# A change to a kernel

A Trainium2 kernel in raw Bass. Each change is traced through the code before it is run; then its result is given, and at the end why.

## The inputs

The reference program's inputs, by name, type and shape:

~~~text
x: float32 [8192, 128]
adj: float32 [8192, 8192]
L0_gnn_W: float32 [128, 128]
L1_gnn_weight: float32 [128, 128]
L1_gnn_bias: float32 [128]
~~~

## The kernel

This version passes the check below. Parts that the changes do not touch are left out, as marked.

~~~python
from contextlib import ExitStack
import concourse.bass as bass
from concourse import mybir
P = 128
N = 8192
C = 128
NB = N // P
PARTS = 3
CHUNK = 2048
NCH = N // CHUNK
GROUP = 4
NG = NB // GROUP
PANEL = 1024
NP = N // PANEL
PB = PANEL // P
BANK = 512
BITS = 8
NQ = NB // BITS
ALPHA, BETA = 0.1, 0.5
LN_EPS = 1e-5
MIN_NORM = 1e-15
MIN_SQ = 1e-30
MAX_NORM = 1.0 - 1e-5
ATANH_CLIP = 1.0 - 1e-7
TWO = 2.0
BIT = 0x40404040
ALU = mybir.AluOpType
ACT = mybir.ActivationFunctionType
AX = mybir.AxisListType.X
# ... lines 30 to 35 left out
ATANH = ["one_minus", "inv_one_minus", "v", "u", "u_minus_1", "is_one", "log_fixed", "denominator",
# ... lines 37 to 46 left out
E1_ACT = ["mT0", "mT1", "centered_sq", "std", "x1T", "x1_squares", "mx_squares", "xn", "mxn",
          "x_log", "tanh", "h_squares", "n2", "h_log", "part0", "part1", "part2"]
E2_DVE = ["relu", "s_sq", "r_sq", "floor_s", "th_clipped",
          *["s_" + s for s in ATANH],
          "inv_un", "kappa", "kk", "w_sq", "floor_w", "tw_clipped", "inv_wn", "kt", "kappa2",
# ... lines 52 to 54 left out
def step_value(steps, round_, name):
    return round_ * len(steps) + steps.index(name) + 1
def build(nc, x, adj, W0, W1, bias, out, x1_dram):
    with ExitStack() as ctx:
        def sb(name, shape, dt):
            return ctx.enter_context(nc.sbuf_tensor(name, shape, dt))
        def sem(name):
            return ctx.enter_context(nc.semaphore(name))
# ... lines 63 to 69 left out
        y_rest = work[:, split_bytes + 8192:split_bytes + 24576].bitcast(F32).rearrange("p (s n) -> p s n", s=4)
        adjT = sb("adjT", [P, NQ, N], U8)
        acc_space = sb("acc_space", [P, N], F32)
        rows = [acc_space[:, i * PANEL:(i + 1) * PANEL].rearrange("p (b c) -> p b c", b=PB) for i in range(8)]
        x_rows, x_scaled, colT, x1_rows, centered, squares, h_rows, spare = rows
        slots_space = sb("slots", [P, BITS * PANEL], U8)
        plane = slots_space[:, :].rearrange("p (k n) -> p k n", k=BITS)
# ... lines 77 to 90 left out
        ps = [ctx.enter_context(nc.psum_tensor(f"ps{i}", [P, PANEL], F32)) for i in range(4)]
        panel_ps = ps[0:2]
        sums_ps = ps[2][:, 0:3 * NB].rearrange("p (b v) -> p b v", b=NB)
        packed_ps = ps[2][:, BANK:2 * BANK].bitcast(BF16).rearrange("p (q i) -> p q i", q=NQ)
        weights_ps = ps[3]
        turn_ps = ps[0:2]
# ... lines 97 to 111 left out
        s_turned = sem("units_turned")
        s_stored = sem("units_stored")
        s_summed = sem("rows_summed")
        s_rs = sem("row_sum_steps")
# ... lines 116 to 151 left out
        s_e2d = sem("epilogue2_dve")
        s_e2a = sem("epilogue2_act")
        s_e2t = sem("epilogue2_turned")
# ... lines 155 to 160 left out
        def wide(v):
            return v.unsqueeze(2).to_broadcast([P, PB, C])
        gspace = adjT[:, :, :].rearrange("p q n -> p (q n)").bitcast(F32)
        XW = C + 2
# ... lines 165 to 169 left out
        G_SUMS = NB * NCH
        G_Y = G_SUMS + NB * PB
        G_XT = G_Y + NB * NP
# ... lines 173 to 178 left out
            def __init__(self, base):
                self.base, self.at = base, {}
            def __getitem__(self, name):
                i = self.base + self.at.setdefault(name, len(self.at))
                assert (i + 1) * PB <= row_values.shape[1]
                return row_values[:, i * PB:(i + 1) * PB]
        val1, val2 = Row(0), Row(0)
        mm_blocks = mm_ps[:, :].rearrange("p (b c) -> p b c", b=PB)
        tr_blocks = tr_ps[:, :].rearrange("p (b c) -> p b c", b=PB)
        acc_blocks = acc[:, :].rearrange("p (b c) -> p b c", b=PB)
# ... lines 189 to 191 left out
        def apart(eng):
            eng.sem_inc(s_apart, 1)
        block = ctx.enter_context(nc.Block())
        @block.sync
        def _(sp):
            def load_row_block(r, first):
                for c in range(NCH):
                    if not first:
                        sp.wait_ge(s_counted, r * NCH + c - NCH + 1)
                        sp.wait_ge(s_conv, r * NCH + c - NCH + 1)
                    sp.dma_start(adj_in[:, c, :], adj_rows[r, :, c * CHUNK:(c + 1) * CHUNK]).then_inc(s_adj[c], 16)
            def load_x_group(g, first):
                if not first:
                    sp.wait_ge(s_xs, g)
                sp.dma_start(x_in[:, :, :], x_groups[g]).then_inc(s_x, 16)
# ... lines 207 to 220 left out
            def x_panel(t, first):
                if not first:
                    sp.wait_ge(s_e1d, step_value(E1_DVE, t - 1, "with_x"))
                    sp.wait_ge(s_xsc, t)
                sp.dma_start(x_rows, x_panels[t]).then_inc(s_xrows, 16)
            def x1_store(e):
                sp.wait_ge(s_e1d, step_value(E1_DVE, e, "x1"))
                sp.dma_start(x1_panels[e], x1_rows).then_inc(s_x1out, 16)
            def x1_load(e, first):
                if not first:
                    sp.wait_ge(s_e2d, step_value(E2_DVE, e - 1, "with_x1"))
                sp.dma_start(x_rows, x1_panels[e]).then_inc(s_x1in, 16)
            def out_store(e):
                sp.wait_ge(s_e2d, step_value(E2_DVE, e, "out"))
                sp.dma_start(out_panels[e], x1_rows).then_inc(s_out, 16)
            def binary():
                sp.wait_ge(s_yturn, NP)
                x_panel(0, True)
                with sp.Fori(1, NP) as t:
                    x_panel(t, False)
                    x1_store(t - 1)
                x1_store(NP - 1)
                sp.wait_ge(s_x1out, 16 * NP)
                x1_load(0, True)
                with sp.Fori(1, NP) as e:
                    out_store(e - 1)
                    x1_load(e, False)
                out_store(NP - 1)
                sp.wait_ge(s_out, 16 * NP)
            def general():
                def chunk(n, dst, src):
                    sp.wait_ge(s_gused, n)
                    sp.dma_start(dst, src).then_inc(s_gload, 16)
                sp.wait_ge(s_stored, NB)
                sp.dma_start(gx[:, :, 0:C], x.rearrange("(b p) c -> p b c", p=P)).then_inc(s_gx, 16)
                sp.dma_start(gchunk, adj_rows[0, :, 0:CHUNK]).then_inc(s_gload, 16)
# ... lines 257 to 266 left out
                def row_chunks(e, base):
                    with sp.Fori(0, PB) as b:
                        with sp.Fori(0, NP) as q:
                            chunk(base + e * NB + b * NP + q, gchunk[:, 0:PANEL],
                                  adj_rows[e * PB + b][:, bass.ds(q * PANEL, PANEL)])
# ... lines 272 to 293 left out
        def _(pool):
# ... lines 295 to 301 left out
            def split_x(g, parity, early):
                pool.wait_ge(s_x, 16 * (g + 1))
                if not early:
                    pool.wait_ge(s_panel, (g - 1) * NP)
                apart(pool)
# ... lines 307 to 329 left out
        def _(act):
            def count(r, parity):
                for c in range(NCH):
                    act.wait_ge(s_adj[c], 16 * (r + 1))
                    act.wait_ge(s_counted, r * NCH + c)
                    nc.scalar.activation(sink, adj_in[:, c, :].bitcast(U32), ACT.Sign,
                                         accum_out=row_counts[:, parity, c:c + 1]).then_inc(s_counted, 1)
            def store(r):
                act.wait_ge(s_turned, r + 1)
                nc.scalar.activation(adjT[:, :, bass.ds(r * P, P)], packed_ps, ACT.Copy).then_inc(s_stored, 1)
            count(0, 0)
            for u in range(1, GROUP):
# ... lines 342 to 369 left out
            def bias_norm():
                act.wait_ge(s_bias, 3)
                nc.scalar.activation(bias_stats[:, 2:3], bias_stats[:, 1:2], ACT.Sqrt).then_inc(s_bias_act, 1)
                act.wait_ge(s_bias_act, 1)
                nc.scalar.activation(bias_stats[:, 3:4], bias_stats[:, 2:3], ACT.Tanh).then_inc(s_bias_act, 1)
            def epilogue1(r, contracted, first=False):
                def after_dve(name):
                    act.wait_ge(s_e1d, step_value(E1_DVE, r, name))
                order = iter(E1_ACT)
                def did(name, ins):
                    assert next(order) == name
                    ins.then_inc(s_e1a, 1)
                v = val1
                if not first:
                    act.wait_ge(s_s3, r)
                for h in range(2):
# ... lines 386 to 394 left out
                act.wait_ge(s_s3, r + 1)
                did("mx_squares", nc.scalar.activation(h_rows, mm_blocks, ACT.Square))
                after_dve("floor_mx")
                did("xn", nc.scalar.activation(v["xn"], v["x_sq"], ACT.Sqrt))
# ... lines 399 to 403 left out
                after_dve("h2")
                did("h_squares", nc.scalar.activation(squares, h_rows, ACT.Square))
                after_dve("floor_h")
                did("n2", nc.scalar.activation(v["n2"], v["h_sq"], ACT.Sqrt))
                after_dve("h_u")
                did("h_log", nc.scalar.activation(v["log"], v["u"], ACT.Ln))
                for k, name in enumerate(["xt", "rest1", "rest2"]):
                    after_dve(name)
                    dst = xt_parts[:, k, bass.ds(r * PB, PB), :]
                    did(f"part{k}", nc.scalar.activation(dst, [h_rows, spare, squares][k], ACT.Copy))
            def epilogue2(r, contracted, first=False):
                def after_dve(name):
                    act.wait_ge(s_e2d, step_value(E2_DVE, r, name))
                order = iter(E2_ACT)
                def did(name, ins):
                    assert next(order) == name
                    ins.then_inc(s_e2a, 1)
                v = val2
                if not first:
                    act.wait_ge(s_e2t, r)
                for h in range(2):
                    act.wait_ge(*contracted[h])
                    did(f"sT{h}", nc.scalar.copy(colT[:, bank_blocks[h]], acc_blocks[:, bank_blocks[h]]))
                act.wait_ge(s_e2t, r + 1)
                did("s_squares", nc.scalar.activation(squares, mm_blocks, ACT.Square))
                after_dve("relu")
                did("r_squares", nc.scalar.activation(spare, h_rows, ACT.Square))
                after_dve("floor_s")
                did("un", nc.scalar.activation(v["un"], v["s_sq"], ACT.Sqrt))
# ... lines 433 to 444 left out
            def binary():
                roots_and_parts()
                bias_norm()
                def banks(t):
                    return (s_acc, 2 * t + 1), (s_acc, 2 * t + 2)
                def banks_xt(e):
                    return (s_acc, 2 * NP + e + 1), (s_used, (NP + e + 1) * NB)
                epilogue1(0, banks(0), first=True)
                with act.Fori(1, NP) as e:
                    epilogue1(e, banks(e))
                epilogue2(0, banks_xt(0), first=True)
                with act.Fori(1, NP) as e:
                    epilogue2(e, banks_xt(e))
# ... lines 458 to 464 left out
                def turned_chunk(n, base):
                    act.wait_ge(s_gused, base + n + 1)
                    nc.scalar.activation(gturned, tr_blocks, ACT.Copy, scale=TWO).then_inc(s_gturned, 1)
                def panel(e, base, epilogue, first=False):
                    with act.Fori(0, NB) as i:
                        turned_chunk(e * NB + i, base)
                    rows_before = 0 if base == G_Y else NB
                    turned = (s_gcol, rows_before + PB * (e + 1))
                    epilogue(e, (turned, turned), first)
# ... lines 474 to 482 left out
        def _(pe):
            pe.wait_ge(s_ident, 3)
            def panel(g, parity, n, early):
                i = g * NP + n
                if not early or n >= 2:
                    pe.wait_ge(s_added, i - 1)
                apart(pe)
                for u in range(GROUP):
                    for s in range(PARTS):
                        for h in range(PANEL // BANK):
                            col = n * PANEL + h * BANK
                            mm = nc.tensor.matmul(panel_ps[n % 2][:, h * BANK:(h + 1) * BANK],
                                                  x_parts[:, parity, s, u, :], adj8[:, parity, u, col:col + BANK],
                                                  start=(u == 0 and s == 0), stop=(u == GROUP - 1 and s == PARTS - 1))
                mm.then_inc(s_panel, 1)
            def turn(g, u, first):
                r = g * GROUP + u
                pe.wait_ge(s_packed16, r + 1)
                if not first:
                    pe.wait_ge(s_stored, r)
                for q in range(NQ):
                    mm = nc.tensor.transpose(packed_ps[:, q, :], packed16[:, q * P:(q + 1) * P], ident16[:, :])
                mm.then_inc(s_turned, 1)
            def sums(g, parity, u, first):
                r = g * GROUP + u
                pe.wait_ge(s_rs_ready, r + 1)
                apart(pe)
                for b in range(NB):
                    mm = nc.tensor.matmul(sums_ps[:, b, :], adj8[:, parity, u, b * P:(b + 1) * P],
                                          sum_parts[:, u % 2, 0:3], start=(first and b == 0), stop=True,
                                          skip_group_check=True)
                mm.then_inc(s_rs_used, 1)
            def group(g, parity, second=False):
                for u in range(GROUP):
                    if u == 0:
                        pe.wait_ge(s_conv, g * GROUP * NCH)
                        pe.wait_ge(s_xs, g)
                    panel(g - 1, 1 - parity, 2 * u, second)
                    panel(g - 1, 1 - parity, 2 * u + 1, second)
                    turn(g, u, False)
                    sums(g, parity, u, False)
# ... lines 524 to 537 left out
            def turn_y(b):
                pe.wait_ge(s_added, NG * NP - (b == 0))
                if b >= 2:
                    pe.wait_ge(s_ydve, 3 * (b - 2) + 1)
                for k in range(PB):
                    mm = nc.tensor.transpose(turn_ps[b % 2][:, k * P:(k + 1) * P],
                                             acc_space[:, (b * PB + k) * P:(b * PB + k + 1) * P], ident[:, :])
                mm.then_inc(s_yturn, 1)
            def contract(t, parts, q, first, fresh_parts=False):
                if fresh_parts:
                    pe.wait_ge(s_yact, PARTS * (q + 1))
                for k in range(BITS):
                    pe.wait_ge(s_plane, t * NB + q * BITS + k + 1)
                    apart(pe)
                    for s in range(PARTS):
                        w = parts[:, s, q * BITS + k, :]
                        for h in range(PANEL // BANK):
                            mm = nc.tensor.matmul(acc[:, h * BANK:(h + 1) * BANK], w,
                                                  plane[:, k, h * BANK:(h + 1) * BANK].bitcast(F8),
                                                  start=(first and k == 0 and s == 0), stop=True,
                                                  skip_group_check=True)
                    mm.then_inc(s_used, 1)
            def contract_first():
                for s in range(PARTS):
                    pe.wait_ge(s_yact, s + 1)
                    for k in range(BITS):
                        if s == 0:
                            pe.wait_ge(s_plane, k + 1)
                        for h in range(PANEL // BANK):
                            mm = nc.tensor.matmul(acc[:, h * BANK:(h + 1) * BANK], y_parts[:, s, k, :],
                                                  plane[:, k, h * BANK:(h + 1) * BANK].bitcast(F8),
                                                  start=(k == 0 and s == 0), stop=True, skip_group_check=True)
                        if s == PARTS - 1:
                            mm.then_inc(s_used, 1)
            def contract_bank(t, parts, q, h, first):
                for k in range(BITS):
# ... lines 574 to 576 left out
                    for s in range(PARTS):
                        mm = nc.tensor.matmul(acc[:, h * BANK:(h + 1) * BANK], parts[:, s, q * BITS + k, :],
                                              plane[:, k, h * BANK:(h + 1) * BANK].bitcast(F8),
                                              start=(first and k == 0 and s == 0), stop=True,
                                              skip_group_check=True)
                    if h == 1:
                        mm.then_inc(s_used, 1)
                return mm
            def contract_start(t, parts, copied):
                for h in range(2):
                    copied(h)
                    contract_bank(t, parts, 0, h, True)
            def contract_end_with_x(t, parts):
                for h in range(2):
                    contract_bank(t, parts, NQ - 1, h, False)
                    pe.wait_ge(s_xsc, t + 1)
                    for b in range(*bank_blocks[h].indices(PB)):
                        mm = nc.tensor.matmul(acc[:, b * P:(b + 1) * P], x_scaled[:, b, :], ident[:, :],
                                              start=False, stop=True, skip_group_check=True)
                    mm.then_inc(s_acc, 1)
            def contract_end(t, parts):
                contract_bank(t, parts, NQ - 1, 0, False).then_inc(s_acc, 1)
                contract_bank(t, parts, NQ - 1, 1, False)
            def combine(r, first=False):
                if first:
                    pe.wait_ge(s_prep, 2)
                else:
                    pe.wait_ge(s_e1d, step_value(E1_DVE, r - 1, "h_part"))
                pe.wait_ge(s_e1a, step_value(E1_ACT, r, "mT1"))
                for b in range(PB):
                    mm = nc.tensor.matmul(mm_ps[:, b * P:(b + 1) * P], colT[:, b, :], V, start=True, stop=True)
                mm.then_inc(s_s1, 1)
            def turn_x1(r):
                pe.wait_ge(s_e1d, step_value(E1_DVE, r, "x1"))
                for b in range(PB):
                    mm = nc.tensor.transpose(tr_ps[:, b * P:(b + 1) * P], x1_rows[:, b, :], ident[:, :])
                mm.then_inc(s_s2, 1)
            def map_x1(r):
                pe.wait_ge(s_e1a, step_value(E1_ACT, r, "x1T"))
                for b in range(PB):
                    mm = nc.tensor.matmul(mm_ps[:, b * P:(b + 1) * P], colT[:, b, :], W1T, start=True, stop=True)
                mm.then_inc(s_s3, 1)
            def turn_s(r, first=False):
                if not first:
                    pe.wait_ge(s_e2d, step_value(E2_DVE, r - 1, "r_sq"))
                pe.wait_ge(s_e2a, step_value(E2_ACT, r, "sT1"))
                for b in range(PB):
                    mm = nc.tensor.transpose(mm_ps[:, b * P:(b + 1) * P], colT[:, b, :], ident[:, :])
                mm.then_inc(s_e2t, 1)
            def contraction_with_epilogue1(t, parts, first=False):
                def copied(h):
                    pe.wait_ge(s_e1a, step_value(E1_ACT, t - 1, f"mT{h}"))
                    apart(pe)
# ... lines 630 to 635 left out
                map_x1(t - 1)
                for q in range(4, NQ - 1):
                    contract(t, parts, q, False)
            def turn_weights():
                pe.wait_ge(s_const, 48)
                nc.tensor.transpose(weights_ps[:, 0:C], w_in[:, 0, :], ident[:, :])
                nc.tensor.transpose(weights_ps[:, C:2 * C], w_in[:, 1, :], ident[:, :]).then_inc(s_wT, 1)
            def phase2_panel(t, first=False):
                contraction_with_epilogue1(t, y_parts, first)
                contract_end_with_x(t, y_parts)
            def contraction_with_epilogue2(t, first=False):
                def copied(h):
                    pe.wait_ge(s_e2a, step_value(E2_ACT, t - NP - 1, f"sT{h}"))
                    apart(pe)
                contract_start(t, xt_parts, copied)
                turn_s(t - NP - 1, first)
                for q in range(1, NQ - 1):
                    contract(t, xt_parts, q, False)
                contract_end(t, xt_parts)
            def binary():
                turn_y(0)
                turn_y(1)
                contract_first()
                turn_y(2)
                for q in range(1, NQ - 1):
                    contract(0, y_parts, q, False, fresh_parts=True)
                    if q + 2 < NP:
                        turn_y(q + 2)
                turn_weights()
                pe.wait_ge(s_yact, PARTS * NQ)
                contract_end_with_x(0, y_parts)
                phase2_panel(1, True)
                with pe.Fori(2, NP) as t:
                    phase2_panel(t)
                contraction_with_epilogue1(NP, xt_parts)
                pe.wait_ge(s_e1a, step_value(E1_ACT, NP - 1, "part2"))
                contract_end(NP, xt_parts)
                contraction_with_epilogue2(NP + 1, True)
                with pe.Fori(NP + 2, 2 * NP) as t:
                    contraction_with_epilogue2(t)
                turn_s(NP - 1)
            def general():
# ... lines 678 to 682 left out
                def strip(j, g, first):
                    pe.wait_ge(s_gload, 16 * (G_SUMS + 1) + 16 * (j * PB + g))
                    for k in range(PB):
                        mm = nc.tensor.matmul(sums, gchunk[:, k * P:(k + 1) * P],
                                              gx[:, bass.ds(g * PB + k, 1), :].rearrange("p o w -> p (o w)"),
                                              start=(first and k == 0), stop=True, skip_group_check=True)
                    mm.then_inc(s_gused, 1)
                with pe.Fori(0, NB) as j:
# ... lines 691 to 694 left out
                def row_chunk(n, q, base, first):
                    pe.wait_ge(s_gload, 16 * (base + 1) + 16 * n)
                    for k in range(PB):
                        mm = nc.tensor.transpose(tr_ps[:, k * P:(k + 1) * P], gchunk[:, k * P:(k + 1) * P], ident[:, :])
                    mm.then_inc(s_gused, 1)
                    pe.wait_ge(s_gturned, (base - G_Y + 1) + n)
                    for k in range(PB):
                        mm = nc.tensor.matmul(weights_ps[:, 0:C], gturned[:, k, :],
                                              gfull[:, bass.ds(q * PB + k, 1), :].rearrange("p o c -> p (o c)"),
                                              start=(first and k == 0), stop=True, skip_group_check=True)
                    mm.then_inc(s_gmm, 1)
                def panel_rows(e, base):
                    with pe.Fori(0, PB) as b:
                        n = e * NB + b * NP
                        row_chunk(n, 0, base, True)
                        with pe.Fori(1, NP) as q:
                            row_chunk(n + q, q, base, False)
                        pe.wait_ge(s_grow, ((base - G_Y) // NP + 1) + e * PB + b)
                        nc.tensor.matmul(acc[:, bass.ds(b * P, P)], grow, ident[:, :],
                                         start=True, stop=True, skip_group_check=True).then_inc(s_gcol, 1)
                pe.wait_ge(s_gdve, NB + 4 + 4 * NB)
                def panel_y(e, first=False):
                    panel_rows(e, G_Y)
                    combine(e, first)
                    turn_x1(e)
                    map_x1(e)
                def panel_xt(e, first=False):
                    panel_rows(e, G_XT)
                    turn_s(e, first)
# ... lines 724 to 735 left out
        def _(dve):
            def chained(semaphore, value, ins):
                ins.then_inc(semaphore, 1)
                dve.wait_ge(semaphore, value)
            dve.wait_ge(s_ident, 4)
            def convert(g, parity, u, early):
                r = g * GROUP + u
                if not early and u == 0:
                    dve.wait_ge(s_panel, (g - 1) * NP)
                for c in range(NCH):
                    dve.wait_ge(s_adj[c], 16 * (r + 1))
                    apart(dve)
                    nc.vector.tensor_scalar(adj8[:, parity, u, c * CHUNK:(c + 1) * CHUNK], adj_in[:, c, :],
                                            1.0, TWO, ALU.is_equal, ALU.mult, saturate=False).then_inc(s_conv, 1)
            def pack(g, parity, u, first=False):
                r = g * GROUP + u
                dve.wait_ge(s_conv, NCH * (r + 1))
                src = adj8[:, parity, u, :].bitcast(U32).rearrange("p (q k w) -> p k q w", q=NQ, k=BITS)
                dst = packed.bitcast(U32).rearrange("p (q w) -> p q w", q=NQ)
                chained(s_pack, r * BITS + 1, nc.vector.tensor_scalar(dst, src[:, 0], 6, None, ALU.logical_shift_right))
                for k in range(1, BITS):
# ... lines 757 to 759 left out
                    chained(s_pack, r * BITS + k + 1, ins)
                if not first:
                    dve.wait_ge(s_turned, r)
                    apart(dve)
                nc.vector.tensor_copy(packed16, packed).then_inc(s_packed16, 1)
            def row_sum(g, u, first):
                r = g * GROUP + u
                dve.wait_ge(s_counted, NCH * (r + 1))
                d = degree[:, bass.ds(r, 1)]
                chained(s_summed, r + 1, nc.vector.tensor_reduce(d, row_counts[:, u % 2, :], AX, ALU.add))
                if not (first and u < 2):
                    dve.wait_ge(s_rs_used, r - 1)
                apart(dve)
                part = sum_parts[:, u % 2]
                chained(s_rs, r + 1, nc.vector.tensor_copy(part[:, 1:2], d))
                nc.vector.tensor_tensor(part[:, 2:3], d, part[:, 1:2], ALU.subtract).then_inc(s_rs_ready, 1)
            def add_panel(g, n, first=False):
                i = g * NP + n
                dve.wait_ge(s_panel, i + 1)
                dst = acc_space[:, n * PANEL:(n + 1) * PANEL]
                if first:
                    nc.vector.tensor_copy(dst, panel_ps[n % 2][:, :]).then_inc(s_added, 1)
                else:
                    nc.vector.tensor_tensor(dst, dst, panel_ps[n % 2][:, :], ALU.add).then_inc(s_added, 1)
            def group(g, parity, early=False):
                for u in range(GROUP):
                    convert(g, parity, u, early)
                    pack(g, parity, u)
                    add_panel(g - 1, 2 * u, early)
                    row_sum(g, u, False)
                    add_panel(g - 1, 2 * u + 1, early)
            for u in range(GROUP):
                convert(0, 0, u, True)
                pack(0, 0, u, first=(u == 0))
                row_sum(0, u, True)
            group(1, 1, early=True)
            with dve.Fori(1, NG // 2) as pair:
                group(2 * pair, 0)
                group(2 * pair + 1, 1)
            add_panel(NG - 1, 0)
            fl = bias_stats
            dve.wait_ge(s_rs_used, NB)
            nc.vector.tensor_reduce(fl[:, 8:9], sums_ps[:, :, 0], AX, ALU.add).then_inc(s_flag_dve, 1)
            nc.vector.tensor_reduce(fl[:, 9:10], degree[:, :], AX, ALU.add).then_inc(s_flag_dve, 1)
            dve.wait_ge(s_flag_dve, 2)
            chained(s_flag_dve, 3, nc.vector.scalar_tensor_tensor(
                out=fl[:, 10:11].bitcast(I32), in0=fl[:, 9:10], scalar=-TWO, in1=fl[:, 8:9], op0=ALU.mult, op1=ALU.add))
            nc.vector.tensor_scalar(fl[:, 16:17].bitcast(I32), fl[:, 10:11].bitcast(I32), 1023, None,
                                    ALU.bitwise_and).then_inc(s_flag_dve, 1)
            nc.vector.tensor_scalar(fl[:, 17:18].bitcast(I32), fl[:, 10:11].bitcast(I32), 10, None,
                                    ALU.arith_shift_right).then_inc(s_flag_dve, 1)
            dve.wait_ge(s_flag_dve, 5)
            nc.vector.tensor_copy(fl[:, 12:13], fl[:, 16:17].bitcast(I32)).then_inc(s_flag_dve, 1)
            nc.vector.tensor_copy(fl[:, 13:14], fl[:, 17:18].bitcast(I32)).then_inc(s_flag_dve, 1)
            add_panel(NG - 1, 1)
            add_panel(NG - 1, 2)
            dve.wait_ge(s_flag_pool, 1)
            chained(s_flag_dve, 8, nc.vector.scalar_tensor_tensor(
                out=fl[:, 18:19], in0=fl[:, 15:16], scalar=1024.0, in1=fl[:, 14:15], op0=ALU.mult, op1=ALU.add))
            nc.vector.tensor_scalar(flag[:, :], fl[:, 18:19], 0.0, None, ALU.not_equal).then_inc(s_flag, 1)
            add_panel(NG - 1, 3)
            dve.wait_ge(s_flag, 1)
            not_binary = dve.value_load(flag[0:1, 0:1])
            def edge_degrees():
                dve.wait_ge(s_panel, (NG - 1) * NP)
                nc.vector.tensor_copy(edge_ratio, sums_ps[:, :, 1]).then_inc(s_edge, 1)
                nc.vector.reciprocal(edge_root, sums_ps[:, :, 0]).then_inc(s_edge, 1)
                dve.wait_ge(s_edge, 2)
                chained(s_edge, 3, nc.vector.tensor_tensor(edge_ratio, edge_ratio, sums_ps[:, :, 2], ALU.add))
                chained(s_edge, 4, nc.vector.tensor_tensor(edge_ratio, edge_ratio, edge_root, ALU.mult))
                dve.wait_ge(s_edge_act, 2)
                chained(s_edge, 5, nc.vector.reciprocal(y_scale, edge_root))
                chained(s_edge, 6, nc.vector.tensor_scalar(y_scale, y_scale, 1.0 / (TWO * TWO), None, ALU.mult))
                chained(s_edge, 7, nc.vector.reciprocal(node_scale, degree_root))
                chained(s_edge, 8, nc.vector.tensor_scalar(node_scale, node_scale, 1.0 - ALPHA, None, ALU.mult))
            def split_y(b):
                sl = slice(b * PB, (b + 1) * PB)
                full = y_full[:, b % 2, :].rearrange("p (b c) -> p b c", b=PB)
                rest1 = y_rest[:, 2 * (b % 2), :].rearrange("p (b c) -> p b c", b=PB)
                rest2 = y_rest[:, 2 * (b % 2) + 1, :].rearrange("p (b c) -> p b c", b=PB)
                turned = turn_ps[b % 2][:, :].rearrange("p (b c) -> p b c", b=PB)
                dve.wait_ge(s_yturn, b + 1)
                if b >= 2:
                    dve.wait_ge(s_yact, 3 * (b - 1))
                chained(s_ydve, 3 * b + 1, nc.vector.tensor_tensor(full, turned, wide(y_scale[:, sl]), ALU.mult))
                dve.wait_ge(s_yact, 3 * b + 1)
                chained(s_ydve, 3 * b + 2, nc.vector.tensor_tensor(rest1, full, y_parts[:, 0, sl, :], ALU.subtract))
                dve.wait_ge(s_yact, 3 * b + 2)
                nc.vector.tensor_tensor(rest2, rest1, y_parts[:, 1, sl, :], ALU.subtract).then_inc(s_ydve, 1)
            def unpack(t, p, q, first=False):
                for k in range(BITS):
                    if not first:
                        dve.wait_ge(s_used, t * NB + q * BITS + k - BITS + 1)
                    shift = ALU.logical_shift_left if k <= 6 else ALU.logical_shift_right
                    src = adjT32[:, bass.ds(q, 1), bass.ds(p * (PANEL // 4), PANEL // 4)].rearrange("p o n -> p (o n)")
                    nc.vector.tensor_scalar(plane32[:, k, :], src, abs(6 - k), BIT, shift,
                                            ALU.bitwise_and).then_inc(s_plane, 1)
            def scale_x(t, first=False):
                dve.wait_ge(s_xrows, 16 * (t + 1))
                if not first:
                    dve.wait_ge(s_acc, 2 * t)
                nc.vector.scalar_tensor_tensor(out=x_scaled, in0=x_rows, scalar=ALPHA / (1.0 - ALPHA),
                                               in1=wide(degree_root[:, bass.ds(t * PB, PB)]),
                                               op0=ALU.mult, op1=ALU.mult).then_inc(s_xsc, 1)
            def steps(names, semaphore, r):
                order = iter(names)
                def did(name, ins):
                    assert next(order) == name, name
                    chained(semaphore, step_value(names, r, name), ins)
                return did
            def tt(out_, a, b, op):
                return nc.vector.tensor_tensor(out_, a, b, op)
            def ts(out_, a, s1, op1, s2=None, op2=ALU.bypass):
                return nc.vector.tensor_scalar(out_, a, s1, s2, op1, op2)
            def stt(out_, a, s, b, op0, op1):
                return nc.vector.scalar_tensor_tensor(out=out_, in0=a, scalar=s, in1=b, op0=op0, op1=op1)
            def log_argument(did, pre, v, c):
                did(pre + "one_minus", ts(v["om"], c, -1.0, ALU.mult, 1.0, ALU.add))
                did(pre + "inv_one_minus", nc.vector.reciprocal(v["iom"], v["om"]))
                did(pre + "v", stt(v["w"], c, 2.0, v["iom"], ALU.mult, ALU.mult))
                did(pre + "u", ts(v["u"], v["w"], 1.0, ALU.add))
                did(pre + "u_minus_1", ts(v["d"], v["u"], -1.0, ALU.add))
                did(pre + "is_one", ts(v["z"], v["d"], 0.0, ALU.is_equal))
            def log_result(did, pre, v):
                did(pre + "log_fixed", tt(v["lf"], v["log"], v["z"], ALU.add))
                did(pre + "denominator", tt(v["dd"], v["d"], v["z"], ALU.add))
                did(pre + "inv_denominator", nc.vector.reciprocal(v["idd"], v["dd"]))
                did(pre + "ratio", tt(v["rr"], v["w"], v["idd"], ALU.mult))
                did(pre + "atanh", stt(v["atanh"], v["lf"], 0.5, v["rr"], ALU.mult, ALU.mult))
            def normalize_1(did, v):
                did("row_sum", nc.vector.tensor_reduce(v["sum"], x1_rows, AX, ALU.add))
                did("mean", ts(v["mean"], v["sum"], 1.0 / C, ALU.mult))
                did("centered", tt(centered, x1_rows, wide(v["mean"]), ALU.subtract))
            def normalize_2(did, v, after_act, last):
                after_act("centered_sq")
                did("square_sum", nc.vector.tensor_reduce(v["sqs"], squares, AX, ALU.add))
                did("variance", ts(v["variance"], v["sqs"], 1.0 / C, ALU.mult, LN_EPS, ALU.add))
                after_act("std")
                did("inv_std", nc.vector.reciprocal(v["istd"], v["std"]))
                did(last, tt(x1_rows, centered, wide(v["istd"]), ALU.mult))
            def epilogue1(r, between, first=False):
                did = steps(E1_DVE, s_e1d, r)
                v = val1
                def after_act(name):
                    dve.wait_ge(s_e1a, step_value(E1_ACT, r, name))
                dve.wait_ge(s_s1, r + 1)
                if not first:
                    dve.wait_ge(s_x1out, 16 * r)
                did("scaled", tt(x1_rows, mm_blocks, wide(node_scale[:, bass.ds(r * PB, PB)]), ALU.mult))
                did("with_x", tt(x1_rows, x1_rows, x_rows, ALU.add))
                normalize_1(did, v)
                between(0)
                normalize_2(did, v, after_act, "x1")
                between(1)
                after_act("x1_squares")
                did("x_sq", nc.vector.tensor_reduce(v["x_sq"], squares, AX, ALU.add))
                after_act("mx_squares")
                did("mx_sq", nc.vector.tensor_reduce(v["mx_sq"], h_rows, AX, ALU.add))
                bias_wide = hyp_bias.unsqueeze(1).to_broadcast([P, PB, C])
                did("bias_product", tt(squares, mm_blocks, bias_wide, ALU.mult))
                did("dot", nc.vector.tensor_reduce(v["dot"], squares, AX, ALU.add))
                did("floor_x", ts(v["x_sq"], v["x_sq"], MIN_SQ, ALU.max))
                did("floor_mx", ts(v["mx_sq"], v["mx_sq"], MIN_SQ, ALU.max))
                after_act("mxn")
                did("clip_x", ts(v["c"], v["xn"], ATANH_CLIP, ALU.min))
                log_argument(did, "x_", v, v["c"])
                after_act("x_log")
                log_result(did, "x_", v)
                between(2)
                did("inv_xn", nc.vector.reciprocal(v["ixn"], v["xn"]))
                did("ratio_norms", tt(v["rn"], v["mxn"], v["ixn"], ALU.mult))
                did("tanh_arg", tt(v["tanh_arg"], v["rn"], v["atanh"], ALU.mult))
                after_act("tanh")
                did("t_clipped", ts(v["tc"], v["t"], MAX_NORM, ALU.min))
                did("inv_mxn", nc.vector.reciprocal(v["imxn"], v["mxn"]))
                did("a", tt(v["a"], v["tc"], v["imxn"], ALU.mult))
                did("aa", tt(v["aa"], v["a"], v["a"], ALU.mult))
                did("x2", tt(v["x2"], v["aa"], v["mx_sq"], ALU.mult))
                did("xy2", stt(v["xy2"], v["dot"], 2.0, v["a"], ALU.mult, ALU.mult))
                did("x2y2", ts(v["x2y2"], v["x2"], y2, ALU.mult))
                did("den", stt(v["den"], v["xy2"], 1.0, v["x2y2"], ALU.add, ALU.add))
                did("den_floor", ts(v["den"], v["den"], MIN_NORM, ALU.max))
                did("inv_den", nc.vector.reciprocal(v["iden"], v["den"]))
                did("num", ts(v["num"], v["xy2"], 1.0, ALU.add, y2, ALU.add))
                did("num_a", tt(v["na"], v["num"], v["a"], ALU.mult))
                did("A", tt(v["A"], v["na"], v["iden"], ALU.mult))
                did("one_minus_x2", ts(v["omx"], v["x2"], -1.0, ALU.mult, 1.0, ALU.add))
                did("B", tt(v["B"], v["omx"], v["iden"], ALU.mult))
                did("h_part", tt(h_rows, mm_blocks, wide(v["A"]), ALU.mult))
                did("b_part", tt(spare, bias_wide, wide(v["B"]), ALU.mult))
                did("h2", tt(h_rows, h_rows, spare, ALU.add))
                between(3)
                after_act("h_squares")
                did("h_sq", nc.vector.tensor_reduce(v["h_sq"], squares, AX, ALU.add))
                did("floor_h", ts(v["h_sq"], v["h_sq"], MIN_SQ, ALU.max))
                after_act("n2")
                did("clip_h", ts(v["c"], v["n2"], MAX_NORM, ALU.min))
                log_argument(did, "h_", v, v["c"])
                after_act("h_log")
                log_result(did, "h_", v)
                did("inv_n2", nc.vector.reciprocal(v["in2"], v["n2"]))
                did("kappa", stt(v["kappa"], v["atanh"], 1.0 / TWO, v["in2"], ALU.mult, ALU.mult))
                did("xt", tt(h_rows, h_rows, wide(v["kappa"]), ALU.mult))
                between(4)
                after_act("part0")
                blocks = bass.ds(r * PB, PB)
                did("rest1", tt(spare, h_rows, xt_parts[:, 0, blocks, :], ALU.subtract))
                after_act("part1")
                did("rest2", tt(squares, spare, xt_parts[:, 1, blocks, :], ALU.subtract))
                between(5)
            def epilogue2(r, between, first=False):
                did = steps(E2_DVE, s_e2d, r)
                v = val2
                def after_act(name):
                    dve.wait_ge(s_e2a, step_value(E2_ACT, r, name))
                dve.wait_ge(s_e2t, r + 1)
                after_act("s_squares")
                did("relu", ts(h_rows, mm_blocks, 0.0, ALU.max))
                did("s_sq", nc.vector.tensor_reduce(v["s_sq"], squares, AX, ALU.add))
                after_act("r_squares")
                did("r_sq", nc.vector.tensor_reduce(v["r_sq"], spare, AX, ALU.add))
                did("floor_s", ts(v["s_sq"], v["s_sq"], MIN_SQ, ALU.max))
                after_act("th")
                did("th_clipped", ts(v["c"], v["th"], MAX_NORM, ALU.min))
                log_argument(did, "s_", v, v["c"])
                after_act("s_log")
                log_result(did, "s_", v)
                did("inv_un", nc.vector.reciprocal(v["iun"], v["un"]))
                did("kappa", tt(v["kappa"], v["atanh"], v["iun"], ALU.mult))
                did("kk", tt(v["kk"], v["kappa"], v["kappa"], ALU.mult))
                did("w_sq", tt(v["w_sq"], v["kk"], v["r_sq"], ALU.mult))
                did("floor_w", ts(v["w_sq"], v["w_sq"], MIN_SQ, ALU.max))
                between(0)
                after_act("tw")
                did("tw_clipped", ts(v["twc"], v["tw"], MAX_NORM, ALU.min))
                did("inv_wn", nc.vector.reciprocal(v["iwn"], v["wn"]))
                did("kt", tt(v["kt"], v["kappa"], v["twc"], ALU.mult))
                did("kappa2", tt(v["k2"], v["kt"], v["iwn"], ALU.mult))
                dve.wait_ge(s_x1in, 16 * (r + 1))
                if not first:
                    dve.wait_ge(s_out, 16 * r)
                did("scaled", tt(x1_rows, h_rows, wide(v["k2"]), ALU.mult))
                did("with_x1", tt(x1_rows, x1_rows, x_rows, ALU.add))
                between(1)
                normalize_1(did, v)
                normalize_2(did, v, after_act, "out")
            def unpack_all(t, p, q0, q1):
                if q1 - q0 == 1:
                    unpack(t, p, q0)
                else:
                    apart(dve)
                    with dve.Fori(q0, q1) as q:
                        unpack(t, p, q)
            y2 = bias_stats[:, 7:8]
            def prepare_weights():
                bs = bias_stats
                scratch = squares[:, 0, :]
                dve.wait_ge(s_const, 48)
                chained(s_bias, 1, nc.vector.tensor_tensor(scratch, hyp_bias, hyp_bias, ALU.mult))
                chained(s_bias, 2, nc.vector.tensor_reduce(bs[:, 0:1], scratch, AX, ALU.add))
                chained(s_bias, 3, nc.vector.tensor_scalar(bs[:, 1:2], bs[:, 0:1], MIN_SQ, None, ALU.max))
                dve.wait_ge(s_bias_act, 2)
                chained(s_bias, 4, nc.vector.tensor_scalar(bs[:, 4:5], bs[:, 3:4], MAX_NORM, None, ALU.min))
                chained(s_bias, 5, nc.vector.reciprocal(bs[:, 5:6], bs[:, 2:3]))
                chained(s_bias, 6, nc.vector.tensor_tensor(bs[:, 6:7], bs[:, 4:5], bs[:, 5:6], ALU.mult))
                chained(s_bias, 7, nc.vector.tensor_scalar(hyp_bias, hyp_bias, bs[:, 6:7], None, ALU.mult))
                chained(s_bias, 8, nc.vector.tensor_tensor(scratch, hyp_bias, hyp_bias, ALU.mult))
                chained(s_bias, 9, nc.vector.tensor_reduce(y2, scratch, AX, ALU.add))
                dve.wait_ge(s_wT, 1)
                assert BETA == 0.5
                chained(s_bias, 10, nc.vector.tensor_tensor(V, weights_ps[:, 0:C], ident[:, :], ALU.add))
                nc.vector.tensor_scalar(V, V, BETA, None, ALU.mult).then_inc(s_prep, 1)
                nc.vector.tensor_copy(W1T, weights_ps[:, C:2 * C]).then_inc(s_prep, 1)
            def panel_with_epilogue1(t, p, first=False, last=False):
                def between(i):
                    if i < 4:
                        unpack_all(t, p, *[(2, 3), (3, 5), (5, 6), (6, 7)][i])
                    elif i == (5 if last else 4):
                        unpack_all(t, p, 7, 8)
                unpack_all(t, p, 0, 2)
                epilogue1(t - 1, between, first)
            def panel_with_epilogue2(t, first=False):
                def between(i):
                    unpack_all(t, t - NP, *[(3, 4), (4, 6)][i])
                unpack_all(t, t - NP, 0, 3)
                epilogue2(t - NP - 1, between, first)
                unpack_all(t, t - NP, 6, 8)
            def at_once(i):
                pass
            def binary():
                edge_degrees()
                for n in range(NP // 2, NP):
                    add_panel(NG - 1, n)
                dve.wait_ge(s_stored, NB)
                for q in range(NQ - 1):
                    split_y(q)
                    unpack(0, 0, q, first=(q == 0))
                split_y(NQ - 1)
                scale_x(0, first=True)
                unpack(0, 0, NQ - 1)
                prepare_weights()
                panel_with_epilogue1(1, 1, first=True)
                scale_x(1)
                with dve.Fori(2, NP) as t:
                    panel_with_epilogue1(t, t)
                    scale_x(t)
                panel_with_epilogue1(NP, 0, last=True)
                panel_with_epilogue2(NP + 1, True)
                with dve.Fori(NP + 2, 2 * NP) as t:
                    panel_with_epilogue2(t)
                epilogue2(NP - 1, at_once)
            def general():
                for n in range(NP // 2, NP):
                    add_panel(NG - 1, n)
                dve.wait_ge(s_added, NG * NP)
                prepare_weights()
                with dve.Fori(0, NB) as r:
                    for c in range(NCH):
                        dve.wait_ge(s_gload, 16 * (r * NCH + c + 1))
                        nc.vector.tensor_reduce(gvals[:, 4 + c:5 + c], gchunk, AX, ALU.add).then_inc(s_gused, 1)
                    dve.wait_ge(s_gused, (r + 1) * NCH)
                    chained(s_gdve, r + 1, nc.vector.tensor_reduce(degree[:, bass.ds(r, 1)], gvals[:, 4:4 + NCH], AX, ALU.add))
                dve.wait_ge(s_gx, 16)
                nc.vector.tensor_copy(gx[:, :, C:C + 1], degree[:, :].unsqueeze(2)).then_inc(s_gdve, 1)
                nc.vector.memset(gx[:, :, C + 1:C + 2], 1.0).then_inc(s_gdve, 1)
                dve.wait_ge(s_gact, 1)
                chained(s_gdve, NB + 3, nc.vector.reciprocal(node_scale, degree_root))
                chained(s_gdve, NB + 4, nc.vector.tensor_scalar(node_scale, node_scale, 1.0 - ALPHA, None, ALU.mult))
                sums = weights_ps[:, 0:XW]
                with dve.Fori(0, NB) as j:
                    n = NB + 4 + 4 * j
                    dve.wait_ge(s_gused, G_SUMS + PB + j * PB)
                    chained(s_gdve, n + 1, nc.vector.reciprocal(gvals[:, 0:1], sums[:, C + 1:C + 2]))
                    chained(s_gdve, n + 2, nc.vector.tensor_tensor(gvals[:, 1:2], sums[:, C:C + 1], gvals[:, 0:1], ALU.mult))
                    dve.wait_ge(s_gact, j + 2)
                    chained(s_gdve, n + 3, nc.vector.reciprocal(gvals[:, 3:4], gvals[:, 2:3]))
                    out_ = gfull[:, bass.ds(j, 1), :].rearrange("p o c -> p (o c)")
                    chained(s_gdve, n + 4, nc.vector.tensor_scalar(out_, sums[:, 0:C], gvals[:, 3:4], 1.0 / TWO, ALU.mult, ALU.mult))
                def panel_y(e, first=False):
                    dve.wait_ge(s_xrows, 16 * (e + 1))
                    apart(dve)
                    with dve.Fori(0, PB) as b:
                        block_x = x_rows[:, bass.ds(b, 1), :].rearrange("p o c -> p (o c)")
                        nc.vector.tensor_scalar(gshare, block_x, degree_root[:, bass.ds(e * PB + b, 1)],
                                                ALPHA / (1.0 - ALPHA), ALU.mult, ALU.mult).then_inc(s_xsc, 1)
                        dve.wait_ge(s_xsc, e * PB + b + 1)
                        dve.wait_ge(s_gmm, (e * PB + b + 1) * NP)
                        chained(s_grow, e * PB + b + 1, nc.vector.tensor_tensor(grow, gshare, weights_ps[:, 0:C], ALU.add))
                    epilogue1(e, at_once, first)
                def panel_xt(e, first=False):
                    with dve.Fori(0, PB) as b:
                        dve.wait_ge(s_gmm, NP * (NB + 1) + (e * PB + b) * NP)
                        nc.vector.tensor_copy(grow, weights_ps[:, 0:C]).then_inc(s_grow, 1)
                    epilogue2(e, at_once, first)
                panel_y(0, True)
                with dve.Fori(1, NP) as e:
                    panel_y(e)
                dve.wait_ge(s_e1a, step_value(E1_ACT, NP - 1, "part2"))
                n = NB + 4 + 4 * NB
                for i in range(NP):
                    sl = slice(i * PB, (i + 1) * PB)
                    chained(s_gdve, n + 2 * i + 1, nc.vector.tensor_tensor(
                        gfull[:, sl, :], xt_parts[:, 2, sl, :], xt_parts[:, 1, sl, :], ALU.add))
                    chained(s_gdve, n + 2 * i + 2, nc.vector.tensor_tensor(
                        gfull[:, sl, :], gfull[:, sl, :], xt_parts[:, 0, sl, :], ALU.add))
                panel_xt(0, True)
                with dve.Fori(1, NP) as e:
                    panel_xt(e)
            with dve.If(not_binary == 0):
                binary()
            with dve.If(not_binary != 0):
                general()
_INS = ["x", "adj", "L0_gnn_W", "L1_gnn_weight", "L1_gnn_bias"]
def kernel(**inputs):
    import numpy as _np
    import concourse.bacc as _bacc
    from concourse import mybir as _mybir
    from concourse.bass_utils import run_bass_kernel_spmd as _run
    nc = _bacc.Bacc("TRN2", target_bir_lowering=False, num_devices=1)
    arrays, args = {}, []
    for name in _INS:
        a = _np.ascontiguousarray(inputs[name])
        arrays[f"in_{name}"] = a
        args.append(nc.dram_tensor(f"in_{name}", a.shape, _mybir.dt.from_np(a.dtype), kind="ExternalInput").ap())
    out = nc.dram_tensor("out_0", (N, C), _mybir.dt.float32, kind="ExternalOutput").ap()
    x1_dram = nc.dram_tensor("x1", (N, C), _mybir.dt.float32, kind="Internal").ap()
    build(nc, *args, out, x1_dram)
    r = _run(nc, [arrays], core_ids=[0])
    return r.results[0]["out_0"]
~~~

## The check

Each version is built for the chip and then run in the instruction-level simulator with its race detector on. The run must end, and the outputs must be finite and agree with the reference within bounds. A version can fail by a data race, a semaphore race, a deadlock, NaN or inf, wrong values, a read of memory that it has not written, or a refusal by the build. The simulator fills memory that was never written with NaN and refuses most reads of bytes that still belong to an earlier tile.

## Change 1, to the kernel above

~~~diff
--- before.py
+++ after.py
@@ -973,8 +973,8 @@
                 def after_act(name):
                     dve.wait_ge(s_e2a, step_value(E2_ACT, r, name))
                 dve.wait_ge(s_e2t, r + 1)
+                did("relu", ts(h_rows, mm_blocks, 0.0, ALU.max))
                 after_act("s_squares")
-                did("relu", ts(h_rows, mm_blocks, 0.0, ALU.max))
                 did("s_sq", nc.vector.tensor_reduce(v["s_sq"], squares, AX, ALU.add))
                 after_act("r_squares")
                 did("r_sq", nc.vector.tensor_reduce(v["r_sq"], spare, AX, ALU.add))
@@ -1048,12 +1048,14 @@
                 pass
             def binary():
                 edge_degrees()
+                dve.wait_ge(s_stored, NB)
+                unpack(0, 0, 0, first=True)
                 for n in range(NP // 2, NP):
                     add_panel(NG - 1, n)
-                dve.wait_ge(s_stored, NB)
-                for q in range(NQ - 1):
+                split_y(0)
+                for q in range(1, NQ - 1):
                     split_y(q)
-                    unpack(0, 0, q, first=(q == 0))
+                    unpack(0, 0, q)
                 split_y(NQ - 1)
                 scale_x(0, first=True)
                 unpack(0, 0, NQ - 1)
~~~

### Trace

1. The diff, hunk by hunk.
 - Hunk 1, DVE `epilogue2`: `relu` moves ahead of `after_act("s_squares")`. It touches `h_rows` (write), `mm_blocks` over `mm_ps` (read) and `s_e2d`.
 - Hunk 2, DVE `binary`: `dve.wait_ge(s_stored, NB)` and `unpack(0, 0, 0, first=True)` move before the `add_panel(NG - 1, 4..7)` loop. It touches `adjT32`, `plane32`, `s_plane`, `s_used`, `s_added`, `panel_ps`.
 - `split_y(0)` is peeled, and the loop runs q = 1..6 with `split_y(q)` then `unpack(0, 0, q)`.

2. Hunk 1, the readers of `mm_ps`. `dve.wait_ge(s_e2t, r + 1)` is met by the last transpose of `turn_s(r)`. ACT, in its `epilogue2`, has `act.wait_ge(s_e2t, r + 1)` and then `did("s_squares", nc.scalar.activation(squares, mm_blocks, ACT.Square))`. Before the change, `relu` waited for `s_squares`, so ACT's read of `mm_ps` was complete before DVE's read. Now both start on the same semaphore value, and nothing orders them.

3. Question: do two reads matter? `mm_blocks` is `mm_ps[:, :]` as [P, PB, C], that is 1024 fp32 columns, two banks over all four quadrants. Both engines walk the same columns from the same bank. The Trainium skill's PSUM page states that ScalarE read against VectorE read on one bank and quadrant raises `PSUM_COLLISION`, and that colliding reads mostly return wrong data. The check's option for races names a PSUM bank conflict.

4. Is there a hidden order between them? DVE's wait before `relu` is on `s_e2t` only; its earlier waits concern round r-1 or `s_used`. ACT reaches `s_squares` after its `sT1` copy, then waits on `s_e2t`. ACT does not wait for `relu` until `after_dve("relu")`, which follows `s_squares`. Neither direction is ordered. For r = 0, DVE has just run `unpack_all(t, t - NP, 0, 3)` and may arrive late or early; the lack of order holds at every r. At r = 7, `epilogue2(NP - 1, at_once)` has no unpacking left, so DVE is likely already waiting on `s_e2t` >= 8 and both engines start together.

5. Other side of hunk 1: `h_rows` written earlier. Its last readers are ACT's `r_squares` of round r-1, which DVE waited for before `r_sq`, and `scaled` of DVE itself, chained. For r = 0, the readers are `part0` and `rest1`, both waited for in epilogue 1. That write is safe. `turn_s(r + 1)` waits for `r_sq`, after both reads, so the PE write is still ordered. Chain values are unchanged, since `relu` remains the first entry in `E2_DVE`.

6. Hunk 2, deadlock question. `s_stored` reaches NB = 64 when ACT stores every row, after PE `turn(g, u)` for all rows. These need `s_packed16`, which DVE gave in `pack` for group 15 before this code. PE's last panels, `panel(NG - 1, ...)`, wait `s_added >= i - 1`. DVE has added panels 0..3 of group 15 already, so s_added is 124; PE can run panels n = 4 and 5. The turns of group 15 are issued in `group(15)` alongside panels of group 14, before any printed final panels. PE's own final section is in omitted lines 524 to 537, so its exact order is not shown; a turn there that followed panel 6 or 7 would need s_added 125 or more. The `group` body shows turns for its own g within the group, so no turn is left over. ACT's stores need `s_turned` only.

7. Hunk 2, plane writes. `unpack(0,0,0,first=True)` writes `plane32[:, k]` and skips `s_used`, exactly its former call. `plane` lies in `slots_space`, a tensor whose aliases are among omitted lines (63 to 69, 77 to 90). If phase-1 data such as `adj8` lived there, PE's matmuls of the last group's panels 4 and 5 could still read it while DVE writes. `BITS * PANEL` is 8192 bytes per partition; the printed lines do not name another view of it, so this stays unresolved.

8. Peeled loop: q = 1 `unpack(0, 0, 1)` waits `s_used` >= 1 + k, given by `contract_first`, which needs `s_yact` >= 3 and `s_plane` >= 8. `s_yact` 3 comes from ACT on `split_y(0)`. `split_y(1)` needs `s_yturn` 2: PE runs `turn_y(1)` before `contract_first`, and `turn_y(1)` waits `s_added` = 128. At q = 6, `unpack` waits up to 48. `split_y(2)` needs `turn_y(2)`, after `contract_first`, whose plane is already full. No cycle appears. `turn_y(2)` waits `s_ydve` >= 1, met by `split_y(0)`.

9. Weighing: hunk 2 closes on the printed lines apart from the alias in step 7. Hunk 1 leaves ACT's `s_squares` read and DVE's `relu` read of the same `mm_ps` banks unordered in every round, both released by `s_e2t`. The forecast is a PSUM bank conflict reported as a data race.

Verdict before the run: it fails with a data race (chance of passing: 10 in 100).

### Result

The version failed with a data race.

~~~text
PsumBankConflict: PSUM bank conflict (core 0): DVE READ(ps0) and the earlier Activation READ(ps0) both use PSUM bank 0, partitions 0-31, and nothing orders them: the earlier instruction is Activation instruction #487 and engine DVE is only synchronized with Activation instructions through #486.
Prior Instruction I-1113 : ACT Activation wait:S[epilogue2_turned]>=1 out=[dt.float32@acc_space_set+5120:[[8192, 128], [1, 1024]]] in=[dt.float32@ps0_set:[[1024, 128], [1, 1024]], 0, 1, 0] func=ActivationFunctionType.Square  update:S[epilogue2_act]++1
Current Instruction I-10562 : DVE TensorScalarPtr wait:S[epilogue2_turned]>=1 out=[dt.float32@acc_space_set+6144:[[8192, 128], [1, 1024]]] in=[dt.float32@ps0_set:[[1024, 128], [1, 1024]], 0] op0=AluOpType.max reverse0=False op1=AluOpType.bypass reverse1=False apply_transpose=False is_tensor_scalar_addr=False is_scalar_tensor_tensor=False is_tensor_tensor_scan=False negate_second_output=False  update:S[epilogue2_dve]++1
~~~

## Trying a fix

Steps 2 and 4 found this: the prior Activation #487 is `s_squares`, and DVE's current read is `relu`. Both carry `epilogue2_turned` >= 1, so r = 0, and read `ps0_set`. DVE is synchronized only through Activation #486, one instruction short.

~~~diff
--- before.py
+++ after.py
@@ -426,6 +426,6 @@
                     did(f"sT{h}", nc.scalar.copy(colT[:, bank_blocks[h]], acc_blocks[:, bank_blocks[h]]))
                 act.wait_ge(s_e2t, r + 1)
+                after_dve("relu")
                 did("s_squares", nc.scalar.activation(squares, mm_blocks, ACT.Square))
-                after_dve("relu")
                 did("r_squares", nc.scalar.activation(spare, h_rows, ACT.Square))
                 after_dve("floor_s")
~~~

ACT now reads `mm_ps` only after `relu` has completed, so the early `relu` stays and the two reads are ordered. `relu` waits only for `s_e2t`, so no cycle forms. The `r_squares` increment may precede DVE's wait for `s_squares`, but it follows the counted increment on ACT. The run had already passed the early `unpack`; a later hidden fault is the remaining risk. Chance of passing: 90 in 100.

The patched version passed the check.

The pass confirms that ordering the two reads of `mm_ps` cures the fault, with `relu` still ahead of DVE's wait for `s_squares`; the patched version was not run on a chip. It adds no more order than needed: one read had to come first, and the patch picks `relu`. ACT's square gives up starting as soon as `s_e2t` allows. Moving `after_act("s_squares")` back on DVE would also do, but would undo hunk 1.

## Why change 1 failed

The rule that decides the case is in the Trainium skill's PSUM page: two engines may not touch one bank and quadrant at once, read against read included. Before the change, `after_act("s_squares")` ahead of `relu` kept them apart. Results on a chip could be wrong (not run): the page reports `PSUM_COLLISION`, status 1004 and mostly wrong data for ScalarE and VectorE reads that overlap.

The trace in hindsight. One sentence had no support in the printed text when it was written: step 3 says that the check's option for races names a PSUM bank conflict, while the printed check names a data race and a semaphore race. The run's message does name such a conflict, which was counted as a data race. Steps 2 and 4 decided the case and hold. Recounted and correct: `s_added` 124 with panels 4 and 5 free, waits up to 48 at q = 6, `turn_y(1)` needing 128.

Steps 6 and 7 left doubts on omitted lines, the last panels' order and aliases of `slots_space`. The patched version keeps the early `unpack(0, 0, 0, first=True)` and passes, so in the simulator those doubts end; this says nothing of a chip. The trace named no second fault, and the runs showed none.

To carry over. When a PSUM access is moved ahead of a wait on another engine, check whether that wait also kept apart two engines' accesses to one bank and quadrant, because they can collide even when both only read.
